# A change to a kernel

A Trainium2 kernel in raw Bass. Each change is traced through the code before it is run; then its result is given, and at the end why.

## The reference

~~~python
import numpy as np
import jax
import jax.numpy as jnp
def _softmax(x, axis=-1):
    return jax.nn.softmax(x, axis=axis)
def _gelu(x):
    return jax.nn.gelu(x, approximate=True)
def _silu(x):
    return jax.nn.silu(x)
def _sigmoid(x):
    return jax.nn.sigmoid(x)
def _layernorm(x, axis=-1, eps=1e-05):
    m = jnp.mean(x, axis=axis, keepdims=True)
    v = jnp.var(x, axis=axis, keepdims=True)
    return (x - m) / jnp.sqrt(v + eps)
def _scatter_add(tgt, idx, src, axis=0):
    return tgt.at[idx].add(src)
def _segment_sum(src, seg, n):
    return jax.ops.segment_sum(src, seg, n)
kernel_name = 'mk_gps_d1_gnn_r16_dc8996'
def setup_inputs(seed: int=0):
    np.random.seed(seed)
    _w = jnp.asarray
    def _rec_inputs():
        import jax
        import jax.numpy as jnp
        _gk = jax.random.key(seed)
        x = -0.0002117 + 1 * jax.random.normal(jax.random.fold_in(_gk, 1), (6250, 256), jnp.float32)
        src = jax.random.randint(jax.random.fold_in(_gk, 2), (100000,), 0, 6250, jnp.int32)
        dst = jax.random.randint(jax.random.fold_in(_gk, 3), (100000,), 0, 6250, jnp.int32)
        _o = jnp.argsort(dst, stable=True)
        src = src[_o]
        dst = dst[_o]
        edge_weight = jax.random.uniform(jax.random.fold_in(_gk, 12), (100000,), jnp.float32, 0.0, 1)
        return (x, src, dst, edge_weight)
    x, src, dst, edge_weight = _rec_inputs()
    def _L0_gnn_setup():
        import jax, jax.numpy as jnp
        import numpy as np
        N_NODES = 6250
        N_EDGES = 200000
        D_IN = 256
        D_OUT = 256
        key = jax.random.key(seed)
        k1, k2, k3, k4, k5, k6 = jax.random.split(key, 6)
        x = jax.random.normal(k1, (N_NODES, D_IN), dtype=jnp.float32)
        edge_row = jax.random.randint(k2, (N_EDGES,), 0, N_NODES, dtype=jnp.int32)
        edge_col = jax.random.randint(k3, (N_EDGES,), 0, N_NODES, dtype=jnp.int32)
        edge_val = jax.random.uniform(k4, (N_EDGES,), dtype=jnp.float32)
        bound = 1.0 / np.sqrt(D_IN)
        W = jax.random.uniform(k5, (D_OUT, D_IN), minval=-bound, maxval=bound, dtype=jnp.float32)
        b = jax.random.uniform(k6, (D_OUT,), minval=-bound, maxval=bound, dtype=jnp.float32)
        return {'x': x, 'edge_row': edge_row, 'edge_col': edge_col, 'edge_val': edge_val, 'W': W, 'b': b}
    _L0_gnn_all = _L0_gnn_setup()
    _L0_gnn_in = {k: v for k, v in _L0_gnn_all.items() if k in ('W', 'b')}
    del _L0_gnn_all
    def _L0_mix_setup():
        import jax, jax.numpy as jnp
        import numpy as np
        NUM_HEADS = 8
        key = jax.random.key(seed)
        ks = jax.random.split(key, 5)
        B, N, C = (8, 1024, 256)
        x = jax.random.normal(ks[0], (B, N, C), dtype=jnp.float32)
        Wq = jax.random.normal(ks[1], (C, C), dtype=jnp.float32) * 0.02
        Wkv = jax.random.normal(ks[2], (2 * C, C), dtype=jnp.float32) * 0.02
        Wproj = jax.random.normal(ks[3], (C, C), dtype=jnp.float32) * 0.02
        bproj = jnp.zeros((C,), dtype=jnp.float32)
        return {'x': x, 'Wq': Wq, 'Wkv': Wkv, 'Wproj': Wproj, 'bproj': bproj}
    _L0_mix_all = _L0_mix_setup()
    _L0_mix_in = {k: v for k, v in _L0_mix_all.items() if k in ('Wq', 'Wkv', 'Wproj', 'bproj')}
    del _L0_mix_all
    def _L0_ffn_setup():
        import jax, jax.numpy as jnp
        import numpy as np
        B, S, D, H, E, K = (8, 512, 256, 1024, 8, 2)
        key = jax.random.key(seed)
        ks = jax.random.split(key, 7)
        s_in = 1.0 / np.sqrt(D)
        s_hid = 1.0 / np.sqrt(H)
        return {'x': jax.random.normal(ks[0], (B, S, D), dtype=jnp.float32), 'Wg': jax.random.uniform(ks[1], (E, D), jnp.float32, -s_in, s_in), 'bg': jax.random.uniform(ks[2], (E,), jnp.float32, -s_in, s_in), 'W1': jax.random.uniform(ks[3], (E, H, D), jnp.float32, -s_in, s_in), 'b1': jax.random.uniform(ks[4], (E, H), jnp.float32, -s_in, s_in), 'W2': jax.random.uniform(ks[5], (E, D, H), jnp.float32, -s_hid, s_hid), 'b2': jax.random.uniform(ks[6], (E, D), jnp.float32, -s_hid, s_hid)}
    _L0_ffn_all = _L0_ffn_setup()
    _L0_ffn_in = {k: v for k, v in _L0_ffn_all.items() if k in ('Wg', 'bg', 'W1', 'b1', 'W2', 'b2')}
    del _L0_ffn_all
    return {'x': x, 'src': src, 'dst': dst, 'edge_weight': edge_weight, 'L0_gnn_W': _L0_gnn_in['W'], 'L0_gnn_b': _L0_gnn_in['b'], 'L0_mix_Wq': _L0_mix_in['Wq'], 'L0_mix_Wkv': _L0_mix_in['Wkv'], 'L0_mix_Wproj': _L0_mix_in['Wproj'], 'L0_mix_bproj': _L0_mix_in['bproj'], 'L0_ffn_Wg': _L0_ffn_in['Wg'], 'L0_ffn_bg': _L0_ffn_in['bg'], 'L0_ffn_W1': _L0_ffn_in['W1'], 'L0_ffn_b1': _L0_ffn_in['b1'], 'L0_ffn_W2': _L0_ffn_in['W2'], 'L0_ffn_b2': _L0_ffn_in['b2']}
def reference(x, src, dst, edge_weight, L0_gnn_W, L0_gnn_b, L0_mix_Wq, L0_mix_Wkv, L0_mix_Wproj, L0_mix_bproj, L0_ffn_Wg, L0_ffn_bg, L0_ffn_W1, L0_ffn_b1, L0_ffn_W2, L0_ffn_b2):
    import jax
    import jax.numpy as jnp
    def _L0_gnn_ref(x, edge_row, edge_col, edge_val, W, b):
        import jax, jax.numpy as jnp
        import numpy as np
        N_NODES = 6250
        N_EDGES = 200000
        D_IN = 256
        D_OUT = 256
        gathered = edge_val[:, None] * x[edge_col]
        agg = jax.ops.segment_sum(gathered, edge_row, num_segments=N_NODES)
        return jnp.einsum('nd,od->no', agg, W) + b
    def _L0_mix_ref(x, Wq, Wkv, Wproj, bproj):
        import jax, jax.numpy as jnp
        import numpy as np
        NUM_HEADS = 8
        B, N, C = x.shape
        h = NUM_HEADS
        d = C // h
        q = jnp.einsum('bnc,oc->bno', x, Wq).reshape(B, N, h, d).transpose(0, 2, 1, 3)
        kv = jnp.einsum('bnc,oc->bno', x, Wkv).reshape(B, N, 2, h, d)
        k = kv[:, :, 0].transpose(0, 2, 1, 3)
        v = kv[:, :, 1].transpose(0, 2, 1, 3)
        q = jax.nn.elu(q) + 1.0
        k = jax.nn.elu(k) + 1.0
        k_sum = k.sum(axis=2)
        D_inv = 1.0 / jnp.maximum(jnp.einsum('bhnd,bhd->bhn', q, k_sum), 1e-06)
        context = jnp.einsum('bhnd,bhne->bhde', k, v)
        attn = jnp.einsum('bhnd,bhde->bhne', q, context) * D_inv[..., None]
        out = attn.transpose(0, 2, 1, 3).reshape(B, N, C)
        out = jnp.einsum('bnc,oc->bno', out, Wproj) + bproj
        return out
    def _L0_ffn_ref(x, Wg, bg, W1, b1, W2, b2):
        import jax, jax.numpy as jnp
        import numpy as np
        B, S, D, H, E, K = (8, 512, 256, 1024, 8, 2)
        gate_scores = jnp.einsum('bsd,ed->bse', x, Wg) + bg
        topk_scores, topk_idx = jax.lax.top_k(gate_scores, K)
        topk_probs = jax.nn.softmax(topk_scores, axis=-1)
        combine = jnp.sum(topk_probs[..., None] * jax.nn.one_hot(topk_idx, E, dtype=x.dtype), axis=-2)
        out = jnp.zeros_like(x)
        for e in range(E):
            h = jax.nn.relu(jnp.einsum('bsd,hd->bsh', x, W1[e]) + b1[e])
            y = jnp.einsum('bsh,dh->bsd', h, W2[e]) + b2[e]
            out = out + combine[..., e:e + 1] * y
        return out
    xn = _layernorm(x, axis=-1)
    x = x + _L0_gnn_ref(xn, src, dst, edge_weight, L0_gnn_W, L0_gnn_b) + _L0_mix_ref(xn[None], L0_mix_Wq, L0_mix_Wkv, L0_mix_Wproj, L0_mix_bproj)[0]
    x = x + _L0_ffn_ref(_layernorm(x, axis=-1)[None], L0_ffn_Wg, L0_ffn_bg, L0_ffn_W1, L0_ffn_b1, L0_ffn_W2, L0_ffn_b2)[0]
    return x
_drawn_inputs = setup_inputs
def setup_inputs(seed=0):
    import zlib
    import numpy as np
    out = dict(_drawn_inputs(seed))
    spreads = {'L0_mix_bproj': (0.0, 0.1)}
    factors = {'L0_mix_Wq': 8.0,
     'L0_mix_Wkv': 8.0,
     'L0_mix_Wproj': 8.0,
     'L0_ffn_bg': 2.765,
     'L0_ffn_b1': 8.0,
     'L0_ffn_b2': 7.214}
    for name, (base, spread) in spreads.items():
        noise = np.random.default_rng([zlib.crc32(name.encode()), seed]).standard_normal(out[name].shape)
        drawn = base * np.exp(spread * noise) if base else spread * noise
        out[name] = jnp.asarray(drawn.astype(out[name].dtype))
    for name, factor in factors.items():
        out[name] = (out[name] * factor).astype(out[name].dtype)
    return out
~~~

## The kernel

This version passes the check below. Parts that the changes do not touch are left out, as marked.

~~~python
import numpy as np
import concourse.bass as bass
from concourse import mybir
from contextlib import ExitStack
F32, F16, I32, U32, U16 = (mybir.dt.float32, mybir.dt.float16, mybir.dt.int32, mybir.dt.uint32, mybir.dt.uint16)
ALU = mybir.AluOpType
ACT = mybir.ActivationFunctionType
AX = mybir.AxisListType
P = 128
N, D = 6250, 256
NT = -(-N // P)
TAIL = N - (NT - 1) * P
NP = NT * P
# ... lines 14 to 17 left out
EC = GT * NG
RUN, SC, PC = 8, 32, 4
# ... lines 20 to 22 left out
UG, HG, OG, QG, BG, LEAD = 12, 8, 4, 6, 3, 6
GAIN = 6
ET = -(-ETM // (2 * UG)) * 2 * UG
assert EC > EF and GT * P + NT * (RUN - 1) <= SC * P
NE, H, TOP = 8, 1024, 2
MT = (TOP * N + NE * (P - 1)) // P
HB = H // P
DH = D // P
# ... lines 31 to 33 left out
MISC = 3888
REC = 2440
CH = DH * NE * H // 1024
ROW = 2 * D + 2 * NE
class Arena:
    def __init__(self, t, cols):
        self.t, self.at, self.cols = t, 0, cols
    def take(self, n, dt=F32):
        words = n if dt in (F32, I32, U32) else -(-n // 2)
        words += words % 2
        a = self.t[:, self.at:self.at + words]
        self.at += words
        assert self.at <= self.cols, (self.at, self.cols)
        return (a if dt == F32 else a.bitcast(dt))[:, 0:n]
class Core:
    pass
def part_of(at, n):
    return slice(at, at + n) if isinstance(at, int) else bass.ds(at, n)
def matrix(a, n, m):
    return a.rearrange("p (n m) -> p n m", n=n, m=m)
# ... lines 54 to 57 left out
        self.before = self.n + self.k
# ... lines 59 to 62 left out
    def add(self, ins):
        self.k += 1
        ins.then_inc(self.sem, 1)
    def sync(self):
        self.e.wait_ge(self.sem, self.n + self.k)
    def link(self, ins):
        self.add(ins)
        self.sync()
# ... lines 71 to 76 left out
        c.acc = sb("acc", NT * D)
        c.big = sb("big", 4 * 8192)
        c.rec = sb("rec", REC, I32)
        c.pos = sb("pos", ET, I32)
        c.misc = sb("misc", MISC)
# ... lines 82 to 84 left out
        c.before = k.take(P, F16)
        c.column = k.take(P)
        c.idx = [k.take(UG, I32) for _ in range(2)]
        c.spare = k.take(8)
        c.valid = k.take(1)
# ... lines 90 to 92 left out
        c.scale = k.take(2)
        c.descale = k.take(2)
        ps = ctx.enter_context(nc.psum_tensor("ps", [P, 8 * 512], F32))
        c.bank = [ps[:, 512 * i:512 * i + 512] for i in range(8)]
# ... lines 97 to 117 left out
    def __init__(self, j, u, more=True):
        self.j, self.u, self.i, self.more = j, u, j * 4 + u, more
# ... lines 120 to 131 left out
def rank(nc, c, A):
    big, misc, rec = Arena(c.big, 32768), Arena(c.misc, MISC), Arena(c.rec, REC)
    rec.t = c.rec[:, :].bitcast(F32)
    hots = big.take(NT * EC, F16)
# ... lines 136 to 139 left out
    mask, upto, base = (big.take(EC) for _ in range(3))
# ... lines 141 to 147 left out
    number = big.take(64)
# ... lines 149 to 158 left out
    pieces = ring.take(PC * EC * 2, F16).rearrange("p (k n a) -> p k n a", k=PC, a=2)
# ... lines 160 to 167 left out
    numbers = big.at
# ... lines 169 to 174 left out
    nos.at = numbers
# ... lines 176 to 204 left out
    S = lambda name: c.sem("rank_" + name)
# ... lines 206 to 224 left out
    with nc.Block(no_gpsimd_drain=True) as block:
# ... lines 226 to 259 left out
        def _(e):
            g = Chain(e, s_g)
            iota = lambda t, pattern, base=0, by=0: g.add(e.iota(
                t, pattern=pattern, base=base, channel_multiplier=by, allow_small_or_imprecise_dtypes=True))
            select = lambda out, t, op, base, pattern, by, fill=0.0: e.affine_select(
                out=out, in_=t, compare_op=op, fill=fill, base=base, pattern=pattern, channel_multiplier=by).then_inc(s_k, 1)
            e.wait_ge(s_zero, 1)
            e.iota(zeros.bitcast(F16).rearrange("p (n k) -> p n k", k=PC)[:, :, 0], pattern=[[NP // 4 // P, P]], base=0,
                   channel_multiplier=0, allow_small_or_imprecise_dtypes=True).then_inc(s_spread, 1)
# ... lines 269 to 322 left out
        def _(e):
            v = Chain(e, s_c)
            e.memset(src[:, EF:EC], NP + P).then_inc(s_preset, 1)
# ... lines 326 to 338 left out
            for b in range(NT):
                e.tensor_scalar(onehot[:, b, :], blk16, number[:, b:b + 1], None, ALU.is_equal).then_inc(s_hot, 1)
# ... lines 341 to 405 left out
            def whole(n):
# ... lines 407 to 413 left out
                elif n == 2:
                    e.wait_ge(s_int, 1)
                    e.tensor_scalar(blk_i, dst, 2, None, ALU.logical_shift_right).then_inc(s_int, 1)
                else:
                    e.wait_ge(s_whi, 1)
                    e.scalar_tensor_tensor(out=pieces[:, 3, :, :], in0=twice(wgt.bitcast(F32)), scalar=c.gscale[:, 0:1],
                                           in1=pieces[:, 2, :, :], op0=ALU.mult, op1=ALU.subtract).then_inc(s_wlo, 1)
# ... lines 421 to 440 left out
            def column(s):
                across = lambda a: a.rearrange("p (n a) -> p n a", a=1)
                e.tensor_tensor(col_hot[s.u % 2], one(col_no).to_broadcast([P, GT, SC]),
                                across(col16[:, part_of(s.i * GT, GT)]).to_broadcast([P, GT, SC]), ALU.is_equal).then_inc(s_col, 1)
            def hot(s):
# ... lines 446 to 449 left out
                e.tensor_tensor(slot_hot[u], slot_no, one(slot16[:, edges]).to_broadcast([P, P, GT]), ALU.is_equal).then_inc(s_hots, 1)
                e.wait_ge(s_mask, s.i + 1)
                e.tensor_tensor(prod32[u], masks[u].bitcast(I32).rearrange("p (n k c) -> p n k c", n=GT, k=1).to_broadcast([P, GT, PC, SC // 2]),
                                pairs[:, :, edges].rearrange("p k (n c) -> p n k c", c=1).to_broadcast([P, GT, PC, SC // 2]),
                                ALU.bitwise_and).then_inc(s_prod, 1)
# ... lines 455 to 463 left out
        def _(e):
            e.wait_ge(s_k, 2)
            e.copy(pick1, c.ident[:, 0:NT].rearrange("p (t a) -> p t a", a=1).to_broadcast([P, NT, P])).then_inc(s_pick, 1)
# ... lines 467 to 487 left out
            e.activation(pieces[:, 2, :, :], twice(wgt.bitcast(F32)), ACT.Copy, scale=c.gscale[:, 0:1]).then_inc(s_whi, 1)
            e.wait_ge(s_int, 2)
            e.copy(pieces[:, 0, :, :], twice(blk_i)).then_inc(s_piece, 1)
# ... lines 491 to 493 left out
            def norm(s, m):
                passed(e, s_tr, s, m)
                at = s.j * Z + m
                e.activation(xn[m % 2], c.acc3[:, part_of(at, 1), :], ACT.Identity, bias=c.nbias[:, part_of(at, 1)],
                             scale=c.rstd[:, part_of(at, 1)]).then_inc(s_xn, 1)
# ... lines 499 to 503 left out
            def high(s, m):
                e.wait_ge(s_z, s.j * Z + m + 1)
                stored(e, s_zs, s, m)
                e.activation(zo[m % 2][:, 0:D], z_ps[m % 2], ACT.Copy, scale=c.gscale[:, 1:2]).then_inc(s_zh, 1)
            for m in SHARE[0]:
                norm(Turn(0, 0), m)
            def mask(s):
# ... lines 511 to 513 left out
                e.activation(matrix(masks[s.u % 2], GT, SC), col_hot[s.u % 2], ACT.Copy, scale=65535.0).then_inc(s_mask, 1)
            e.wait_ge(s_row, 1)
            e.activation(blk_row[0:1, :], row[0:1, 0:ET], ACT.Copy, scale=float(D)).then_inc(s_blkrow, 1)
# ... lines 517 to 536 left out
        def _(e):
# ... lines 538 to 550 left out
            e.transpose(c.bank[7][0:2, 0:P], most2[:, 0:2], c.ident).then_inc(s_mt, 1)
            e.wait_ge(s_mr, 1)
            e.matmul(c.bank[7][:, 256:260], ones_row[0:2, :], both[0:2, :], start=True, stop=True).then_inc(s_mb, 1)
# ... lines 554 to 615 left out
    def __init__(self, j, u, more=True):
        self.j, self.u, self.more, self.i = j, u, more, j * 2 + u
# ... lines 618 to 642 left out
def collect(nc, c):
    misc = Arena(c.big, 32768)
# ... lines 645 to 648 left out
    S = lambda name: c.sem("collect_" + name)
    s_load, s_blk, s_tr, s_v, s_q, s_w = map(S, ("load", "blk", "tr", "vector", "q", "w"))
    marks = edges(c)
    with nc.Block(no_gpsimd_drain=True) as block:
        @block.sync
        def _(e):
            for r in range(TR):
                k = min(P, ET - r * P)
                e.dma_start(loaded[r][0:k, :], c.rec_d[r * P * RPT:(r * P + k) * RPT, :].rearrange(
                    "(t s) w -> t (s w)", s=RPT)).then_inc(s_load, 16)
            e.dma_start(c.pos[0:1, :], c.blk_d).then_inc(s_blk, 16)
            e.wait_ge(s_blk, 16)
        @block.tensor
        def _(e):
            e.wait_ge(s_load, 16 * TR)
            for k in (1, 0, 2, 3):
                for r in range(TR):
                    n = min(P, ET - r * P)
                    l = e.transpose(parts[k][:, r * P:r * P + n], matrix(loaded[r], P, PC)[0:n, :, k], c.ident16[0:n, 0:n])
                l.then_inc(s_tr, 1)
        @block.scalar
        def _(e):
            e.wait_ge(s_tr, 1)
            e.copy(q_i, parts[1]).then_inc(s_q, 1)
            for k in (2, 3):
                e.wait_ge(s_tr, k + 1)
                e.copy(marks[:, :, k], parts[k]).then_inc(s_w, 1)
        @block.vector
        def _(e):
            v = Chain(e, s_v)
            e.wait_ge(s_q, 1)
            v.add(e.tensor_scalar(dst_i, q_i, 7, None, ALU.logical_shift_right))
            v.link(e.tensor_scalar(q_i, q_i, P - 1, None, ALU.bitwise_and))
            e.wait_ge(s_tr, 2)
            v.add(e.scalar_tensor_tensor(out=marks.bitcast(U16)[:, :, 0], in0=parts[0], scalar=4.0, in1=dst_i,
                                         op0=ALU.mult, op1=ALU.add))
            v.add(e.tensor_copy(marks[:, :, 1], q_i))
            e.wait_ge(s_w, 2)
            v.sync()
def graph(nc, c, A):
    misc, more = Arena(c.misc, MISC), Arena(c.rec, REC)
    more.t = c.rec[:, :].bitcast(F32)
    more.at = 2 * ET
    rows = [misc.take(2 * D, F16) for _ in range(UG)]
    near = [matrix(misc.take(UG * 3), UG, 3) for _ in range(2)]
# ... lines 694 to 696 left out
    CW, CN = 512, 32
# ... lines 698 to 708 left out
    sums = matrix(big.take(DH * (P + 4)), DH, P + 4)
# ... lines 710 to 716 left out
    flat = {k: A[k].rearrange("p a b -> p (a b)") for k in ("w1T", "w2T")}
# ... lines 718 to 728 left out
    S = lambda name: c.sem("graph_" + name)
    s_near, s_idx, s_g, s_same, s_hot = map(S, ("near", "idx", "gpsimd", "same", "hot"))
# ... lines 731 to 740 left out
    idx, spare = c.idx, c.spare
    first = lambda q: isinstance(q, int) and q == 0
# ... lines 743 to 748 left out
        for at, end in ((0, 1), (1, M2), (M2, B0 - 1), (B0 - 1, B0), (B0, B0 + 1), (B0 + 1, M9), (M9, LAST), (LAST, LAST + 1),
                        (LAST + 1, L0), (L0, L0 + 4), (L0 + 4, L1), (L1, L1 + 3), (L1 + 3, L1 + 4), (L1 + 4, LOOPS - 1),
                        (LOOPS - 1, LOOPS)):
# ... lines 752 to 765 left out
    with nc.Block(no_gpsimd_drain=True) as block:
        @block.sync
        def _(e):
# ... lines 769 to 772 left out
            def block_of_x(s, u):
                e.dma_start(xT[u], c.xT_d[part_of(s * P, P), :].rearrange("p (h n) -> p h n", h=DH)).then_inc(s_x[u], 16)
            def w1_chunk(m, u, free):
                if free:
                    e.wait_ge(s_red, m - 3)
                e.dma_start(raw1[:, part_of(m * CW, CW)], flat["w1T"][:, part_of(m * CW, CW)]).then_inc(s_raw1[u], 16)
            def w2_chunk(m, u):
                e.wait_ge(s_red, CN + m - 3)
                e.dma_start(raw2[u], flat["w2T"][:, part_of(m * CW, CW)]).then_inc(s_raw2[u], 16)
# ... lines 782 to 816 left out
            def stage(m, to, sem):
                e.dma_start(to, flat["w2T"][:, part_of(m * CW, CW)]).then_inc(sem, 16)
# ... lines 819 to 825 left out
            e.wait_ge(s_near, 2 * L1)
# ... lines 827 to 830 left out
        def gather(e, g, q, u, tiles=UG):
# ... lines 832 to 841 left out
        def _(e):
            g = Chain(e, s_g)
            gather(e, g, 0, 0)
            gather(e, g, 1, 1)
            with e.Fori(1, LOOPS - 1) as j:
                g.enter(j - 1, 2 * UG // QG)
                for u in range(2):
                    gather(e, g, j * 2 + u, u)
            g.leave(LOOPS - 2)
            gather(e, g, turns - 2, 0)
            gather(e, g, turns - 1, 1, tiles_of(LOOPS - 1) - UG)
        @block.scalar
        def _(e):
            def fetch(q, u):
                if not first(q) and not (isinstance(q, int) and q == 1):
                    e.wait_ge(s_mm[UG - 1], q - 1)
                e.copy(idx[u], marks.bitcast(U16)[:, part_of(q * UG, UG), 0]).then_inc(s_idx, 1)
                e.copy(near[u], marks[:, part_of(q * UG, UG), 1:4]).then_inc(s_near, 1)
            def weigh(j, t):
# ... lines 861 to 864 left out
                for half in range(2):
                    e.activation(hot[t % HG][:, half, :], same[t % OG], ACT.Copy,
                                 scale=near[t // UG][:, t % UG, 1 + half:2 + half]).then_inc(s_hot, 1)
            def features(h, k, s):
                u = 1 - h % 2
                if k == 2 and live(s - 1):
                    e.wait_ge(s_k, s)
                    e.activation(turned[u], k_ps[u], ACT.Relu, scale=-1.0).then_inc(s_kr, 1)
                if k == 3 and live(s - 1):
                    e.wait_ge(s_kr, s)
                    wait(e, s_kf, s - 2)
                    e.activation(ex[u], turned[u], ACT.Exp, scale=-1.0).then_inc(s_ke, 1)
                if k == 4 and live(s - 1):
# ... lines 878 to 880 left out
                    if isinstance(s, int) and s == NT:
                        for m in range(DH):
                            e.copy(o[:, m, P:P + 1], c.valid).then_inc(s_vend, 1)
                        e.activation(o[:, :, 0:P], matrix(v_ps, DH, P), ACT.Copy, scale=c.valid).then_inc(s_vo, 1)
                    else:
                        e.copy(o[:, :, 0:P], matrix(v_ps, DH, P)).then_inc(s_vo, 1)
            def attention(h, k, b):
                u = 1 - h % 2
                flat_q = lambda a: a.rearrange("p a b -> p (a b)")
                if k == 2 and live(b - 1):
                    e.wait_ge(s_q, b)
                    e.activation(turned[u], flat_q(q_ps[u]), ACT.Relu, scale=-1.0).then_inc(s_qr, 1)
                if k == 3 and live(b - 1):
# ... lines 894 to 898 left out
                    e.activation(ex[u], turned[u], ACT.Exp, scale=-1.0).then_inc(s_qe, 1)
# ... lines 900 to 903 left out
            def weights(j, at, h, k, layer, base):
                if k in (1, 4):
# ... lines 906 to 910 left out
                    if layer:
# ... lines 912 to 914 left out
                        else:
                            e.wait_ge(s_staged[n % 4], 16 * ((j - base) * 2 + n // 4 + 1))
                    e.activation(weight(layer, 0, m), unsplit(layer, at, h, u, m), ACT.Copy,
                                 scale=c.scale[:, layer:layer + 1]).then_inc(s_hi, 1)
# ... lines 919 to 938 left out
        def compare(e, j, t):
            wait(e, s_hot, 2 * (j * (2 * UG) + t - OG + 1))
            e.tensor_scalar(same[t % OG], c.column16, near[t // UG % 2][:, t % UG, 0:1], None, ALU.is_equal).then_inc(s_same, 1)
        @block.vector
        def _(e):
# ... lines 944 to 996 left out
            def most_of(j, at, h, k):
                if k == 4:
                    m = j * 4 + h
                    if at < M2:
                        e.wait_ge(s_raw1[h], 16 * (j + 1))
                        part = raw1[:, part_of(m * CW, CW)]
                    else:
                        e.wait_ge(s_raw2[h], 16 * (j - M2 + 1))
                        part = raw2[h]
                    e.tensor_reduce(most[:, part_of(m, 1)], part, AX.X, ALU.max, apply_absolute_value=True).then_inc(s_red, 1)
# ... lines 1007 to 1036 left out
            def turn(j, at):
# ... lines 1038 to 1040 left out
                for t in range(tiles_of(at)):
# ... lines 1042 to 1044 left out
                    if n == UG or n == 2 * UG and at < LOOPS - 1:
                        e.wait_ge(s_near, j * 2 + n // UG + 1)
# ... lines 1047 to 1074 left out
            e.wait_ge(s_near, 1)
# ... lines 1076 to 1079 left out
        def _(e):
# ... lines 1081 to 1100 left out
            def attention(j, h, k, b):
                if k == 0 and live(b - 2):
# ... lines 1103 to 1106 left out
                    for m in range(DH):
                        l = e.matmul(nd_ps[:, m, :], qf[h % 2][:, m, :], sums[:, m, :], start=True, stop=True)
# ... lines 1109 to 1140 left out
            def product(j, t):
# ... lines 1142 to 1146 left out
                e.matmul(o, w[:, 0, :], rows[k][:, 0:D], start=True, stop=False)
                e.matmul(o, w[:, 0, :], rows[k][:, D:2 * D], start=False, stop=False)
                e.matmul(o, w[:, 1, :], rows[k][:, 0:D], start=False, stop=True).then_inc(s_mm[k], 1)
# ... lines 1150 to 1164 left out
def route(nc, c, A):
    misc, more, pos = Arena(c.misc, MISC), Arena(c.rec, REC), Arena(c.pos, ET)
    more.t = c.rec[:, :].bitcast(F32)
    pos.t = c.pos[:, :].bitcast(F32)
    c.prob = [pos.take(NT) for _ in range(TOP)]
    c.slot = [pos.take(NT, I32) for _ in range(TOP)]
    c.expert = pos.take(MT, I32)
    c.token = pos.take(MT, I32)
    c.share = matrix(more.take(NT * NE), NT, NE)
    st = matrix(more.take(NT * 6), NT, 6)
    mean, var, std, rstd = (more.take(NT) for _ in range(4))
    scores = matrix(more.take(NT * NE), NT, NE)
    shared = more.at
    wg = matrix(more.take(DH * NE), DH, NE)
    wg16 = matrix(more.take(DH * 2 * NE, F16), DH, 2 * NE)
    bg, ones = more.take(NE), more.take(P)
    XB, TB, GB, LIFT = 3, 4, 7, 2048.0
# ... lines 1182 to 1188 stand in the diff
    s_score, s_half, s_wh, s_wl = S("score"), S("half"), S("gate_hi"), S("gate_lo")
    s_st = [S(f"store{k}") for k in range(TB)]
    tr_ps = [matrix(c.bank[4 + u][:, 0:D].bitcast(F16), 2 * DH, P) for u in range(2)]
    g_ps = [matrix(c.bank[u][:, 0:GB * 2 * NE], GB, 2 * NE) for u in range(2)]
    bg_ps = c.bank[2][:, 0:NE]
    with nc.Block(no_gpsimd_drain=True) as block:
        @block.sync
        def _(e):
            e.dma_start(wg, A["gate_wT"]).then_inc(s_w, 16)
            e.dma_start(bg[0:1, :], A["gate_b"]).then_inc(s_w, 16)
            e.wait_ge(s_blank, TB)
            for i in range(NT):
                rows = P if i < NT - 1 else TAIL
                e.dma_start(c.out[i * P:i * P + rows, :], c.acc[0:rows, i * D:i * D + D]).then_inc(s_acc, 16)
                e.wait_ge(s_lo, i + 1)
                e.dma_start(c.tok_d[i * P:i * P + P, :], tok[i % TB].bitcast(F32)).then_inc(s_st[i % TB], 16)
            e.dma_start(c.tok_d[NP:NP + P, :], tok[(NT - 1) % TB].bitcast(F32)).then_inc(s_dump, 16)
            e.wait_ge(s_acc, 16 * NT)
            e.wait_ge(s_dump, 16)
            for k in range(TB):
                e.wait_ge(s_st[k], 16 * len(range(k, NT, TB)))
        @block.vector
        def _(e):
# ... lines 1212 to 1217 left out
            def settle(g):
                part = slice(g * GB, g * GB + GB)
                m, x, q = mean[:, part], var[:, part], st[:, part, :]
# ... lines 1221 to 1228 left out
            def invert(g):
                part = slice(g * GB, g * GB + GB)
                e.wait_ge(s_std, g + 1)
                v.link(e.reciprocal(rstd[:, part], std[:, part]))
# ... lines 1233 to 1237 left out
            def score(g):
                e.wait_ge(s_gate, g * GB + GB)
                e.tensor_scalar(scores[:, g * GB:g * GB + GB, :], g_ps[g % 2][:, :, NE:2 * NE], 1.0 / LIFT, None,
                                ALU.mult).then_inc(s_half, 1)
                e.wait_ge(s_half, g + 1)
                e.tensor_tensor(scores[:, g * GB:g * GB + GB, :], g_ps[g % 2][:, :, 0:NE], scores[:, g * GB:g * GB + GB, :],
                                ALU.add).then_inc(s_score, 1)
            for i in range(GB):
                measure(i)
            settle(0)
            e.wait_ge(s_wh, 1)
            v.link(e.tensor_tensor(wg, wg, wg16[:, :, 0:NE], ALU.subtract))
            e.tensor_scalar(wg16[:, :, NE:2 * NE], wg, LIFT, None, ALU.mult).then_inc(s_wl, 1)
            invert(0)
            for i in range(NT):
                norm(i)
                if i + GB < NT:
                    measure(i + GB)
                if i % GB == GB - 1 and i < NT - 1:
                    settle(i // GB + 1)
                    invert(i // GB + 1)
                if i % GB == 3 and i > GB:
                    score(i // GB - 1)
# ... lines 1261 to 1266 stand in the diff
        @block.scalar
        def _(e):
            def deviation(g):
                e.wait_ge(s_var, g + 1)
                e.activation(std[:, g * GB:g * GB + GB], var[:, g * GB:g * GB + GB], ACT.Sqrt).then_inc(s_std, 1)
            def high(i):
                e.wait_ge(s_xn, i + 1)
                if i >= TB:
                    e.wait_ge(s_st[i % TB], 16 * (i // TB))
                    e.wait_ge(s_tr, i - TB + 1)
                e.copy(tok[i % TB][:, 0:D], xn[i % XB]).then_inc(s_hi, 1)
            def turned_copy(i):
                e.wait_ge(s_tr, i + 1)
                if i >= 2:
                    e.wait_ge(s_gate, i - 1)
                e.copy(xT[i % 2], tr_ps[i % 2]).then_inc(s_xt, 1)
            e.wait_ge(s_w, 32)
            e.copy(wg16[:, :, 0:NE], wg).then_inc(s_wh, 1)
            deviation(0)
            for i in range(NT + 2):
                if i < NT:
                    high(i)
                if i >= 2:
                    turned_copy(i - 2)
                if i % GB == GB - 1 and i < NT - 1:
                    deviation(i // GB + 1)
        @block.tensor
        def _(e):
            def turn(i):
                e.wait_ge(s_lo, i + 1)
                if i >= 2:
                    e.wait_ge(s_xt, i - 1)
                for h in range(2 * DH):
                    l = e.transpose(tr_ps[i % 2][:, h, :], tok[i % TB][:, h * P:h * P + P], c.ident16)
                l.then_inc(s_tr, 1)
            def gate(i):
                g, n = i // GB, i % GB
                e.wait_ge(s_xt, i + 1)
                if n == 0 and g >= 2:
                    e.wait_ge(s_score, g - 1)
                o = g_ps[g % 2][:, n, :]
                for h in range(DH):
                    e.matmul(o, xT[i % 2][:, h, :], wg16[:, h, :], start=h == 0, stop=False)
                for h in range(DH):
                    l = e.matmul(o[:, 0:NE], xT[i % 2][:, DH + h, :], wg16[:, h, 0:NE], start=False, stop=h == DH - 1)
                l.then_inc(s_gate, 1)
            e.wait_ge(s_w, 32)
            e.wait_ge(s_ones, 1)
            e.matmul(bg_ps, ones[0:1, :], bg[0:1, :], start=True, stop=True)
            e.wait_ge(s_wl, 1)
            for i in range(NT + 1):
                if i < NT:
                    turn(i)
                if i >= 1:
                    gate(i - 1)
    misc.at = 0
    more.at = shared
    share = c.share
    hot = [matrix(more.take(NT * NE), NT, NE) for _ in range(TOP)]
    mask16 = matrix(more.take(NE * NT, F16), NE, NT)
    ones16 = more.take(P, F16)
    slots, after = matrix(misc.take(NE * NT), NE, NT), matrix(misc.take(NE * NT), NE, NT)
    by_token = matrix(misc.take(NT * NE), NT, NE)
    ones_row = misc.take(NE * NT)
    slot_f = [misc.take(NT) for _ in range(TOP)]
    last_e, past, tiles, ends, shift = (misc.take(NE) for _ in range(5))
    tiles_i = misc.take(2 * NE, I32)
    begun = matrix(misc.take(MT * (NE - 1)), MT, NE - 1)
    order = misc.take(MT)
    gap, ex, total = (misc.take(NT) for _ in range(3))
    best = [misc.take(NT) for _ in range(TOP)]
    rank_of = more.take(NE)
    lead = more.take(NT)
    above, sums = matrix(c.bank[0][:, 0:NE * NT], NE, NT), matrix(c.bank[1][:, 0:NE * NT], NE, NT)
    flat = lambda a: a.rearrange("p a b -> p (a b)")
    turned = lambda a: a.rearrange("p a b -> p b a")
    col = lambda a: a.rearrange("p (t a) -> p t a", a=1)
    s_c, s_mask, s_cnt, s_gap, s_ex = map(S, ("chain2", "mask", "counts", "gap", "ex"))
    s_share, s_stored = S("share"), S("shares_stored")
    with nc.Block(no_gpsimd_drain=True) as block:
        @block.sync
        def _(e):
            e.wait_ge(s_share, 1)
            e.dma_start(c.tok_d[0:NP, D:ROW // 2].rearrange("(t p) w -> p t w", p=P),
                        share).then_inc(s_stored, 16)
        @block.vector
        def _(e):
# ... lines 1354 to 1357 left out
            v.link(e.tensor_scalar(rank_of, c.column[:, 0:NE], -1.0, float(NE), ALU.mult, ALU.add))
            wide = [P, NT, NE]
            v.link(e.tensor_tensor(scores, scores, bg_ps.rearrange("p (a e) -> p a e", a=1).to_broadcast(wide), ALU.add))
            for k in range(TOP):
                v.link(e.tensor_reduce(best[k], scores, AX.X, ALU.max))
                v.link(e.tensor_tensor(hot[k], scores, col(best[k]).to_broadcast(wide), ALU.is_equal))
                v.link(e.tensor_tensor(by_token, hot[k], rank_of.rearrange("p (a e) -> p a e", a=1).to_broadcast(wide), ALU.mult))
                v.link(e.tensor_reduce(lead, by_token, AX.X, ALU.max))
                v.link(e.tensor_tensor(hot[k], by_token, col(lead).to_broadcast(wide), ALU.is_equal))
# ... lines 1367 to 1369 left out
            for k in range(TOP):
                v.add(e.tensor_scalar(hot[k][:, NT - 1, :], hot[k][:, NT - 1, :], c.valid, None, ALU.mult))
# ... lines 1372 to 1377 left out
            v.add(e.tensor_tensor(share, hot[0], col(c.prob[0]).to_broadcast([P, NT, NE]), ALU.mult))
            v.link(e.tensor_tensor(by_token, hot[1], col(c.prob[1]).to_broadcast([P, NT, NE]), ALU.mult))
            e.tensor_tensor(share, share, by_token, ALU.add).then_inc(s_share, 1)
            e.wait_ge(s_cnt, 1)
            v.link(e.tensor_tensor_scan(flat(after), ones_row, flat(sums), 0.0, ALU.mult, ALU.add))
            v.add(e.tensor_copy(last_e, after[:, :, NT - 1]))
            v.link(e.tensor_copy(past[:, 1:NE], after[:, 0:NE - 1, NT - 1]))
            v.add(e.tensor_tensor(slots, after, sums, ALU.subtract))
            v.link(e.tensor_tensor(tiles, last_e, past, ALU.subtract))
            v.link(e.tensor_tensor(slots, slots, above, ALU.add))
            v.link(e.tensor_scalar(tiles_i[:, 0:NE], tiles, P - 1.0, None, ALU.add))
            v.link(e.tensor_scalar(tiles_i[:, NE:2 * NE], tiles_i[:, 0:NE], 7, None, ALU.logical_shift_right))
            v.link(e.tensor_copy(tiles, tiles_i[:, NE:2 * NE]))
            v.link(e.tensor_tensor_scan(ends, ones_row[:, 0:NE], tiles, 0.0, ALU.mult, ALU.add))
            v.link(e.tensor_tensor(shift, ends, tiles, ALU.subtract))
            v.link(e.scalar_tensor_tensor(out=shift, in0=shift, scalar=float(P), in1=past, op0=ALU.mult, op1=ALU.subtract))
            v.link(e.tensor_tensor(slots, slots, col(shift).to_broadcast([P, NE, NT]), ALU.add))
            for k in range(TOP):
                v.link(e.tensor_tensor(by_token, hot[k], turned(slots), ALU.mult))
                v.link(e.tensor_reduce(slot_f[k], by_token, AX.X, ALU.add))
                v.link(e.tensor_copy(c.slot[k], slot_f[k]))
            v.link(e.tensor_tensor(begun, col(c.column[:, 0:MT]).to_broadcast([P, MT, NE - 1]),
                                   ends[:, 0:NE - 1].rearrange("p (a e) -> p a e", a=1).to_broadcast([P, MT, NE - 1]), ALU.is_ge))
            v.link(e.tensor_reduce(order, begun, AX.X, ALU.add))
            v.link(e.tensor_copy(c.expert, order))
            c.routed = v.n + v.k
        @block.scalar
        def _(e):
            e.wait_ge(s_gap, 1)
            e.activation(ex, gap, ACT.Exp).then_inc(s_ex, 1)
        @block.tensor
        def _(e):
            e.wait_ge(s_mask, 1)
# ... lines 1411 to 1490 stand in the diff
    xs = [misc.take(ROW, F16) for _ in range(2)]
    xT = [matrix(misc.take(2 * D, F16), 2 * DH, P) for _ in range(2)]
    b2 = c.acc[:, 0:NE * D]
    shares, weight = ([misc.take(n) for _ in range(2)] for n in (NE, 1))
    y, y2 = ([misc.take(D) for _ in range(2)] for _ in range(2))
    b1 = misc.take(NE * HB)
    b1x = [misc.take(HB) for _ in range(2)]
    hidden = matrix(misc.take(H), HB, P)
    more.at = NT * NE
    high, low = ([matrix(more.take(H, F16), HB, P) for _ in range(2)] for _ in range(2))
    S = lambda name: c.sem("experts_" + name)
    s_b, s_bias, s_bx, s_tr, s_xt, s_h, s_relu, s_high, s_low, s_out, s_y2, s_y, s_g = map(S, (
        "b1", "bias", "b1_x", "tr", "xt", "h", "relu", "high", "low", "out", "y2", "y", "gpsimd"))
    at, to = ([misc.take(1, I32) for _ in range(2)] for _ in range(2))
    AHEAD = 6
    s_xs, s_ys, s_t, s_p, s_wt, s_b2 = [S("xs0"), S("xs1")], [S("ystore0"), S("ystore1")], S("sum"), S("shares"), S("weight"), S("b2")
    tr_ps = [matrix(c.bank[u][:, 0:D].bitcast(F16), 2 * DH, P) for u in range(2)]
    h_ps = [matrix(c.wide[1 + u], HB, P) for u in range(2)]
    y_ps = [c.bank[6], c.bank[7]]
# ... lines 1510 to 1519 left out
    def first(e, s, x, m):
# ... lines 1521 to 1537 left out
        at = x * (2 * D) + m * NE * 2 * D
# ... lines 1539 to 1559 left out
    def result(e, s):
# ... lines 1561 to 1564 left out
        e.activation(y[s.u], y2[s.u], ACT.Copy, scale=weight[s.u]).then_inc(s_y, 1)
# ... lines 1566 to 1574 left out
    with nc.Block(no_gpsimd_drain=True) as block:
        @block.sync
        def _(e):
            e.dma_start(b1, A["b1T"]).then_inc(s_b, 16)
            e.dma_start(b2, A["b2"].rearrange("(a e) d -> a (e d)", a=1).to_broadcast([P, NE * D])).then_inc(s_b2, 16)
            e.wait_ge(s_b2, 16)
        @block.gpsimd
        def _(e):
# ... lines 1583 to 1610 left out
            e.wait_ge(s_ys[0], 16 * (MT // 2 + 1))
            e.wait_ge(s_ys[1], 16 * (MT // 2))
        @block.scalar
        def _(e):
            e.wait_ge(s_b, 16)
            e.activation(b1, b1, ACT.Copy, scale=c.scale[:, 0:1]).then_inc(s_bias, 1)
            e.wait_ge(s_bias, 1)
            known = {}
            def step(s):
                if s.u == 0:
                    some = slice(0, 1) if s.zero else part_of(s.i - 1, 2)
                    _, x = nc.values_load_multi_w_load_instructions(
                        c.expert[0:1, some], engines=[mybir.EngineType.Activation], min_val=0, max_val=NE - 1,
                        skip_runtime_bounds_check_because="a count of at most NE - 1 ends")
                    known[0], known[1] = x[0], x[-1]
                e.wait_ge(s_tr, s.i + 1)
                if not s.fresh:
                    e.wait_ge(s_h, 2 * s.i - 2)
                e.copy(xT[s.u], tr_ps[s.u]).then_inc(s_xt, 1)
                e.copy(shares[s.u], xs[s.u][:, 2 * D:ROW].bitcast(F32)).then_inc(s_p, 1)
                if not s.zero:
                    relu(e, s.prev(), known[s.u])
                    if not s.fresh:
                        result(e, s.prev().prev())
            paired(e, MT, step)
            relu(e, Step(MT // 2, 0), known[1])
            result(e, Step(MT // 2 - 1, 1))
            result(e, Step(MT // 2, 0))
        @block.vector
        def _(e):
            known = {}
            def rest(s):
                if s.u == 0:
                    some = slice(0, 1) if s.zero else part_of(s.i - 1, 2)
                    _, x = nc.values_load_multi_w_load_instructions(
                        c.expert[0:1, some], engines=[mybir.EngineType.DVE], min_val=0, max_val=NE - 1,
                        skip_runtime_bounds_check_because="a count of at most NE - 1 ends")
                    known[0], known[1] = x[0], x[-1]
                for n in range(2):
                    if n and not s.zero:
                        total(e, s.prev(), known[s.u])
                    e.wait_ge(s_relu, 2 * s.i + 1 + n)
                    if not s.fresh and n == 0:
                        e.wait_ge(s_out, s.i - 1)
                    part = slice(n * half, (n + 1) * half)
                    e.tensor_copy(high[s.u][:, part, :], hidden[:, part, :]).then_inc(s_high, 1)
                    e.wait_ge(s_high, 2 * s.i + 1 + n)
                    e.tensor_tensor(low[s.u][:, part, :], hidden[:, part, :], high[s.u][:, part, :], ALU.subtract).then_inc(s_low, 1)
            e.wait_ge(s_b2, 16)
            paired(e, MT, rest)
            total(e, Step(MT // 2, 0), known[1])
        @block.tensor
        def _(e):
            def known(i):
                _, x = nc.values_load_multi_w_load_instructions(
                    c.expert[0:1, i:min(i + KNOWN, MT)], engines=[mybir.EngineType.PE], min_val=0, max_val=NE - 1,
                    skip_runtime_bounds_check_because="a count of at most NE - 1 ends")
                return x
            turn(e, Step(0, 0))
            for i in range(MT):
                if i % KNOWN == 0:
                    x = known(i)
                s = Step(i // 2, i % 2)
                if i < MT - 1:
                    turn(e, s.next())
                for m in range(HB):
                    first(e, s, x[i % KNOWN], m)
                    if i > 0:
                        second(e, s.prev(), before, m)
                before = x[i % KNOWN]
            for m in range(HB):
                second(e, s, before, m)
_INS = ["x", "src", "dst", "edge_weight", "gnn_wT", "gnn_b", "q_wT", "kv_wT", "proj_wT", "proj_b",
        "gate_wT", "gate_b", "w1T", "b1T", "w2T", "b2"]
def kernel(**inputs):
# ... lines 1686 to 1690 left out
    rows = lambda w: w.reshape(DH, P, -1).transpose(1, 0, 2)
# ... lines 1692 to 1709 left out
~~~

## The check

Each version is built for the chip and then run in the instruction-level simulator with its race detector on. The run must end, and the outputs must be finite and agree with the reference within bounds. A version can fail by a data race, a semaphore race, a deadlock, NaN or inf, wrong values, a read of memory that it has not written, or a refusal by the build. The simulator fills memory that was never written with NaN and refuses most reads of bytes that still belong to an earlier tile.

## Change 1, to the kernel above

~~~diff
--- before.py
+++ after.py
@@ -1182,7 +1182,10 @@
     xn = [misc.take(D) for _ in range(XB)]
     xT = [matrix(misc.take(2 * D, F16), 2 * DH, P) for _ in range(2)]
     tok = [misc.take(ROW, F16) for _ in range(TB)]
+    row_no = matrix(misc.take(P * 2 * GB, F16), P, 2 * GB)
+    near_no, nowhere = misc.take(NT), pos.take(MT)
     S = lambda name: c.sem("route_" + name)
+    s_no = S("numbers")
     s_blank, s_acc, s_dump = map(S, ("blank", "acc", "dump"))
     s_w, s_v, s_var, s_std, s_ones, s_xn, s_tr, s_xt, s_gate, s_hi, s_lo = map(S, (
         "weights", "vector", "var", "std", "ones", "xn", "tr", "xt", "gate", "hi", "lo"))
@@ -1261,6 +1264,12 @@
             score(NT // GB - 1)
         @block.gpsimd
         def _(e):
+            e.iota(near_no, pattern=[[0, NT // GB], [P, GB]], base=1, channel_multiplier=1,
+                   allow_small_or_imprecise_dtypes=True).then_inc(s_no, 1)
+            e.iota(row_no, pattern=[[1, P], [0, 2 * GB]], base=0, channel_multiplier=0,
+                   allow_small_or_imprecise_dtypes=True).then_inc(s_no, 1)
+            e.iota(nowhere, pattern=[[0, MT]], base=NP + 1, channel_multiplier=1,
+                   allow_small_or_imprecise_dtypes=True).then_inc(s_no, 1)
             for i in range(NT):
                 e.wait_ge(s_hi, i + 1)
                 e.tensor_tensor(tok[i % TB][:, D:2 * D], xn[i % XB], tok[i % TB][:, 0:D], ALU.subtract).then_inc(s_lo, 1)
@@ -1411,80 +1420,85 @@
             e.wait_ge(s_c, 1)
             e.matmul(flat(above), c.before, flat(mask16), start=True, stop=True)
             e.matmul(flat(sums), ones16, flat(mask16), start=True, stop=True).then_inc(s_cnt, 1)
+    GR = NT // GB
     misc.at, more.at = 0, shared
-    number = misc.take(NT)
-    nowhere = more.take(MT)
-    empty, row_of = more.take(MT), more.take(MT)
-    row_f, tile_f = ([matrix(misc.take(NT), NT // 7, 7) for _ in range(TOP)] for _ in range(2))
-    part = misc.take(NT, I32)
-    hot_row = [matrix(misc.take(7 * P), 7, P) for _ in range(2)]
-    hot_tile = [matrix(misc.take(7 * MT), 7, MT) for _ in range(2)]
-    who = c.bank[2][:, 0:MT]
-    some = lambda a, g: a[:, part_of(g, 1), :].rearrange("p a (t b) -> p (a t) b", b=1)
-    s_n, s_rows, s_tiles = map(S, ("number", "rows", "tiles"))
-    s_used = [S("used0"), S("used1")]
-    s_number = S("numbered")
+    spare = Arena(c.acc, 3 * GB * D)
+    none, sums_f = more.take(MT), more.take(MT)
+    slot_part = [[more.take(NT, I32) for _ in range(TOP)] for _ in range(2)]
+    both16 = [matrix(more.take(GR * 2 * GB, F16), GR, 2 * GB) for _ in range(2)]
+    hot_row = [matrix(spare.take(P * 2 * GB, F16), P, 2 * GB) for _ in range(2)]
+    hot_tile = [matrix(spare.take(MT * 2 * GB, F16), MT, 2 * GB) for _ in range(2)]
+    MW = MT + MT % 2
+    pieces = [misc.take(2 * GB * 2 * MW, F16).rearrange("p (c a m) -> p c a m", a=2, m=MW)[:, :, :, 0:MT] for _ in range(2)]
+    who = matrix(c.bank[2][:, 0:2 * MT], 2, MT)
+    tiled = lambda a, m: a.rearrange("p (a c) -> p a c", a=1).to_broadcast([P, m, 2 * GB])
+    s_rows, s_tiles, s_near, s_group, s_used = map(S, ("rows", "tiles", "near", "group", "used"))
     with nc.Block(no_gpsimd_drain=True) as block:
         @block.sync
         def _(e):
             e.wait_ge(s_stored, 16)
-        @block.gpsimd
-        def _(e):
-            e.iota(number, pattern=[[P, NT]], base=1, channel_multiplier=1,
-                   allow_small_or_imprecise_dtypes=True).then_inc(s_n, 1)
-            e.iota(nowhere, pattern=[[0, MT]], base=NP + 1, channel_multiplier=1,
-                   allow_small_or_imprecise_dtypes=True).then_inc(s_n, 1)
-            e.wait_ge(s_n, 3)
-            def numbers(g):
-                for k in range(TOP):
-                    e.wait_ge(s_tiles, g * TOP + k + 1)
-                    e.tensor_tensor(hot_tile[k], hot_tile[k], some(matrix(number, NT // 7, 7), g).to_broadcast([P, 7, MT]),
-                                    ALU.mult).then_inc(s_number, 1)
-            for g in range(NT // 7):
-                numbers(g)
         @block.vector
         def _(e):
             v = Chain(e, s_c)
             v.n = c.routed
-            e.wait_ge(s_n, 2)
-            e.tensor_tensor(number[:, NT - 1:NT], number[:, NT - 1:NT], c.valid, ALU.mult).then_inc(s_n, 1)
+            e.wait_ge(s_no, 3)
+            e.tensor_tensor(near_no[:, NT - 1:NT], near_no[:, NT - 1:NT], c.valid, ALU.mult).then_inc(s_no, 1)
             for k in range(TOP):
-                v.link(e.tensor_scalar(part, c.slot[k], P - 1, None, ALU.bitwise_and))
-                v.link(e.tensor_copy(flat(row_f[k]), part))
-                v.link(e.tensor_scalar(part, c.slot[k], 7, None, ALU.logical_shift_right))
-                v.link(e.tensor_copy(flat(tile_f[k]), part))
-            def hots(g, first=False):
-                for k in range(TOP):
-                    if not first:
-                        e.wait_ge(s_used[k], g)
-                    e.tensor_tensor(hot_tile[k], c.column[:, 0:MT].rearrange("p (a t) -> p a t", a=1).to_broadcast([P, 7, MT]),
-                                    some(tile_f[k], g).to_broadcast([P, 7, MT]), ALU.is_equal).then_inc(s_tiles, 1)
-                    e.tensor_tensor(hot_row[k], c.column.rearrange("p (a t) -> p a t", a=1).to_broadcast([P, 7, P]),
-                                    some(row_f[k], g).to_broadcast([P, 7, P]), ALU.is_equal).then_inc(s_rows, 1)
-            hots(0, True)
-            with e.Fori(1, NT // 7) as g:
-                hots(g)
+                v.add(e.tensor_scalar(slot_part[1][k], c.slot[k], 7, None, ALU.logical_shift_right))
+                v.add(e.tensor_scalar(slot_part[0][k], c.slot[k], P - 1, None, ALU.bitwise_and))
+            v.sync()
             for k in range(TOP):
-                e.wait_ge(s_used[k], NT // 7)
-            v.add(e.tensor_scalar(empty, who, 0.0, None, ALU.is_equal))
+                v.add(e.tensor_copy(both16[0][:, :, k * GB:k * GB + GB], matrix(slot_part[1][k], GR, GB)))
+            for k in range(TOP):
+                v.add(e.tensor_copy(both16[1][:, :, k * GB:k * GB + GB], matrix(slot_part[0][k], GR, GB)))
             v.sync()
-            v.link(e.tensor_tensor(nowhere, empty, nowhere, ALU.mult))
-            v.link(e.scalar_tensor_tensor(out=row_of, in0=who, scalar=-1.0, in1=nowhere, op0=ALU.add, op1=ALU.add))
-            v.link(e.tensor_copy(c.token, row_of))
+            def hots(g):
+                if g >= 2:
+                    e.wait_ge(s_near, g - 1)
+                e.tensor_tensor(hot_tile[g % 2], row_no[:, 0:MT, :], tiled(both16[0][:, g, :], MT), ALU.is_equal).then_inc(s_tiles, 1)
+                if g >= 2:
+                    e.wait_ge(s_used, g - 1)
+                e.tensor_tensor(hot_row[g % 2], row_no, tiled(both16[1][:, g, :], P), ALU.is_equal).then_inc(s_rows, 1)
+            def group(g):
+                e.wait_ge(s_near, g + 1)
+                e.tensor_scalar(pieces[g % 2][:, :, 1, :], pieces[g % 2][:, :, 0, :], 0.0, float(g), ALU.is_gt,
+                                ALU.mult).then_inc(s_group, 1)
+            hots(0)
+            for g in range(GR):
+                if g < GR - 1:
+                    hots(g + 1)
+                group(g)
+            e.wait_ge(s_used, GR)
+            v.add(e.scalar_tensor_tensor(out=none, in0=who[:, 0, :], scalar=0.0, in1=nowhere, op0=ALU.is_equal, op1=ALU.mult))
+            v.link(e.tensor_scalar(sums_f, who[:, 1, :], float(GB * P), -1.0, ALU.mult, ALU.add))
+            v.link(e.tensor_tensor(sums_f, sums_f, who[:, 0, :], ALU.add))
+            v.link(e.tensor_tensor(c.token, sums_f, none, ALU.add))
+        @block.scalar
+        def _(e):
+            e.wait_ge(s_no, 4)
+            def near(g):
+                e.wait_ge(s_tiles, g + 1)
+                if g >= 2:
+                    e.wait_ge(s_used, g - 1)
+                halves = lambda a, n: a.rearrange("p (k n) m -> p k n m", k=TOP)[:, :, n, :]
+                for n in range(GB):
+                    l = e.activation(halves(pieces[g % 2][:, :, 0, :], n),
+                                     halves(hot_tile[g % 2].rearrange("p m c -> p c m"), n), ACT.Copy,
+                                     scale=near_no[:, g * GB + n:g * GB + n + 1])
+                l.then_inc(s_near, 1)
+            for g in range(GR):
+                near(g)
         @block.tensor
         def _(e):
-            def sums(g, start=False, stop=False):
-                for k in range(TOP):
-                    e.wait_ge(s_rows, g * TOP + k + 1)
-                    e.wait_ge(s_number, g * TOP + k + 1)
-                    for n in range(7):
-                        l = e.matmul(who, hot_row[k][:, n, :], hot_tile[k][:, n, :], start=start and k == n == 0,
-                                     stop=stop and k == TOP - 1 and n == 6)
-                    l.then_inc(s_used[k], 1)
-            sums(0, start=True)
-            with e.Fori(1, NT // 7 - 1) as g:
+            def sums(g):
+                e.wait_ge(s_rows, g + 1)
+                e.wait_ge(s_group, g + 1)
+                for n in range(2 * GB):
+                    l = e.matmul(who, hot_row[g % 2][:, :, n], pieces[g % 2][:, n, :, :], start=g == n == 0,
+                                 stop=g == GR - 1 and n == 2 * GB - 1)
+                l.then_inc(s_used, 1)
+            for g in range(GR):
                 sums(g)
-            sums(NT // 7 - 1, stop=True)
 def experts(nc, c, A):
     misc, more = Arena(c.misc, MISC), Arena(c.rec, REC)
     more.t = c.rec[:, :].bitcast(F32)
~~~

### Trace

1. The hunks in order.
 - Hunk 1 takes `row_no` and `near_no` from `misc`, takes `nowhere` from `pos`, and adds semaphore `s_no`.
 - Hunk 2 has GpSimd issue three iotas at the head of the first routing block, each adding 1 to `s_no`.
 - Hunk 3, allocations: resets `misc.at` to 0 and `more.at` to `shared`. It puts `none`, `sums_f`, `slot_part` and `both16` in `more`, `hot_row` and `hot_tile` in `c.acc`, `pieces` in `misc`, and `who` in bank 2 with 210 columns.
 - Hunk 3, code: removes the GpSimd multiply with `s_n`, `s_number` and the old `s_used` pair. ScalarE `near`, VectorE `hots`/`group` and TensorE `sums` run over 7 groups with `s_rows, s_tiles, s_near, s_group, s_used`.

2. Constants: NT = 49, GB = 7, GR = 7, NP = 6272, MT = (12500 + 1016)//128 = 105, MW = 106. ROW = 528 halves.

3. Space in the first block, in words of `misc`: `xn` is 3 x 256 = 768. `xT` is 2 x 256 = 512, giving 1280. `tok` is 4 x 264 = 1056, giving 2336. `row_no` is 128 x 14 = 1792 halves = 896 words, so it holds [2336, 3232). `near_no` takes 50 words, [3232, 3282). The limit is 3888, so `take` does not assert.

4. `pos` before `nowhere`: `prob` 100, `slot` 100, `expert` 106, `token` 106, total 412, then 106 more, total 518. ET covers at least 100000/128 = 782 edge tiles, so it fits. None of the later printed code in `route` takes from `pos` again, so `nowhere` stays intact.

5. `more` in the last block: `shared` is 392 + 294 + 200 + 392 = 1278. Adding 212, 200 and 100 gives 1790, below 2440. `spare`: 2 x 896 + 2 x 736 = 3264, below 5376. The rows of `c.acc` were stored and `e.wait_ge(s_acc, 16 * NT)` is among the waits that close the first block's sync queue. Both arenas close.

6. Do the iota outputs survive until the last block? `row_no` is written in block one and first read in block three by `hots`. The second block starts with `misc.at = 0`. Its takes are `slots`, `after`, `by_token`, `ones_row` = 4 x 392 = 1568; `slot_f` to 1668; five of 8 to 1708; `tiles_i` to 1724; `begun` 736 to 2460; `order` to 2566; `gap, ex, total` to 2716; `best` to 2816.

7. So words 2336 to 2816 are shared. `begun` from word 612 on, `order`, `gap`, `ex`, `total` and `best` all lie on `row_no`. They are written by `v.link(e.tensor_reduce(best[k], ...))`, by ScalarE `e.activation(ex, gap, ACT.Exp)` and by `v.link(e.tensor_tensor(begun, ...))`. A row of `row_no` is 14 halves, 7 words, so rows 0 to 68 are damaged. Nothing printed rewrites `row_no` afterwards. Row 0 and the rows after it then hold halves of fp32 values of 0.0 or 1.0, not the row number.

8. Does anything order those writes after the iota? The wait `e.wait_ge(s_no, 3)` stands in the third block only. Later GpSimd subtractions raise `s_lo`, which is consumed in block one, so queue order may cover the iota. What the end of a block with `no_gpsimd_drain=True` orders is not printed. This pair stays a possible race; the lost contents do not depend on it.

9. The last block's own takes: `pieces` is 14 x 2 x 106 = 2968 halves = 1484 words each. `pieces[0]` holds [0, 1484) and `pieces[1]` holds [1484, 2968). So `pieces[1]` also lies on `row_no`, over words 2336 to 2968. `near_no` begins at 3232 and is clear of both blocks.

10. Which part of `pieces[1]` overlaps? Word 2336 is half 1704 of the buffer, and one `c` entry is 212 halves, so `c` = 8 (starting at half 1696) to 13 overlap. These are k = 1, n = 1 to 6. `near(1)` writes their `a` = 0 plane and `group(1)` their `a` = 1 plane.

11. The schedule by hand. VectorE issues hot_tile[0], hot_row[0], hot_tile[1], hot_row[1], then `group(0)`. ScalarE `near(1)` waits `s_tiles` >= 2, and g = 1 has no `s_used` wait. `s_tiles` reaches 2 when hot_tile[1] completes. The next VectorE instruction, `e.tensor_tensor(hot_row[g % 2], row_no, ...)` for g = 1, reads all 896 words of `row_no` and raises `s_rows`, for which ScalarE never waits.

12. Could another wait close it? ScalarE waits only on `s_no`, `s_tiles` and, from g = 2, `s_used`. For g = 1 none covers hot_row[1]. So ScalarE writes words 2336 to 2968 while VectorE may read them. Then `hots(2)` waits `s_near` >= 1, which only `near(0)` need meet, and reads `row_no[:, 0:MT, :]`, words 2336 to 3071, against the same `near(1)` writes. These two pairs are unordered on every schedule.

13. Rest of the handshakes. `hots(g)` for g >= 2 waits `s_near` g - 1 before overwriting hot_tile and `s_used` g - 1 before hot_row. `near(g)` waits `s_used` g - 1 before reusing pieces. The last trip, g = 6, waits for 5 and 5, and `e.wait_ge(s_used, GR)` needs 7 increments from 7 groups. There is no cycle. `l.then_inc(s_near, 1)` sits on the last of seven activations, and the Trainium skill's PSUM page calls the ScalarE queue strict FIFO.

14. The `s_no` count: three GpSimd increments, then VectorE's fourth after its wait for 3; ScalarE waits for 4. The old `s_n` and `s_number` waits leave with their block.

15. Numbers and operands: `near_no` is 1 + p + 128n, at most 896, exact in fp16, and 896g + near - 1 gives the token. `who` is 210 fp32 columns, inside bank 2's 512, one accumulation group with start at g = n = 0. VectorE reads at most one tensor from PSUM per instruction, as in `sums_f` with `who[:, 0, :]`. `pieces` is written to SBUF in fp16. The arithmetic would be right with an intact `row_no`.

16. Weighing: the overlap of `row_no` with `pieces[1]` and with the second block's scratch is certain. It would also give wrong tokens, since slots in rows 0 to 68 and most tiles no longer match. But the race detector meets the unordered ScalarE write against the VectorE read of `row_no` before outputs are compared. Forecast: a data race in SBUF, with wrong values behind it.

Verdict before the run: it fails with a data race (chance of passing: 3 in 100).

### Result

The version produced NaN or inf.

~~~text
NonfiniteError: misc has 982 nan elements, 0.5218962585034014%
~~~

## Trying a fix

Steps 7 and 10 found this: 188160 elements is P x MT x 14, the read of `row_no[:, 0:MT, :]` in `hots(0)`. Low halves of `gap`, `ex`, `total`, `best` (245 words) give about 245 x 128 / 32 = 980 NaN. `row_no` needs words clear of scratch and `pieces[1]`.

~~~diff
--- before.py
+++ after.py
@@ -1183,6 +1183,7 @@
     xT = [matrix(misc.take(2 * D, F16), 2 * DH, P) for _ in range(2)]
     tok = [misc.take(ROW, F16) for _ in range(TB)]
+    misc.at = MISC - P * GB
     row_no = matrix(misc.take(P * 2 * GB, F16), P, 2 * GB)
-    near_no, nowhere = misc.take(NT), pos.take(MT)
+    near_no, nowhere = pos.take(NT), pos.take(MT)
     S = lambda name: c.sem("route_" + name)
     s_no = S("numbers")
~~~

`row_no` takes 896 words, [2992, 3888), exactly to `MISC`. The second block ends at 2816 and `pieces[1]` at 2968, so both the corruption and the races of steps 11 and 12 go. `near_no` no longer fits in `misc`; in `pos` the total becomes 568, below the at least 782 words of `ET`. The remaining risk is an early iota meeting unfinished use of these words by `graph`, whose left-out lines hide its layout, or a later fault the NaN hid. Chance of passing: 88 in 100.

The patched version passed the check.

The run confirms that the NaN is gone and that no race shows at the new addresses; no chip ran it, and the two moves were not tested apart. It cures the fault. The NaN is step 7's overlap alone: step 10's `pieces[1]` is written only after `hots(0)` reads. `ET` of at least 782 rests on left-out lines, and so do the writes of `gap` and `total`; the count of about 980 also takes the low halves as random bits. `misc` has no slack behind `row_no`. Taking `row_no` and issuing its iota in the last block, clear of `pieces`, with `near_no` still in `pos`, should also serve; it was not run.

## Why change 1 failed

An `Arena` does not reserve words across blocks: `misc.at = 0` hands them out again, whatever a later block still has to read. Before the change no such constant crossed a reset, since the last block built `number` and `nowhere` itself and compared against `c.column`, which is not a take of `misc`. By the code's own addresses a chip would also compare against overwritten row numbers and produce wrong tokens; not run.

The trace in hindsight. Steps 6 and 7 found the real overlap with the right addresses. Step 7 then described the damage as "halves of fp32 values of 0.0 or 1.0", although it had just listed `ex`, `gap` and `best`. These come from an exponential, a score difference and score maxima, so their low halves are close to arbitrary bits. Their use as fp16 by `e.tensor_tensor(hot_tile[g % 2], row_no[:, 0:MT, :], ...)` was never tested for NaN.

Step 16 put the race first by comparing it only with the final output check. The order in step 11 already showed otherwise: `hots(0)` reads `row_no` at once, while the racing write belongs to `near(1)`, which needs `s_tiles` at 2. The bad operand is therefore met before the racing write is issued.

The unordered pairs of steps 11 and 12 follow from the printed waits, but no run shows them. The patched version does not have them, since `pieces` and `row_no` no longer share words.

To carry over. When a constant is built in one block and read in a later one, sum the takes after each reset of its arena up to that read, the reading block's own takes included. If the clobbered bytes are then read in a narrower float type, ask whether the first such read meets NaN patterns before any later race.
